# A change to a kernel

A Trainium2 kernel in raw Bass. Each change is traced through the code before it is run; then its result is given, and at the end why.

## The inputs

From the reference program:

~~~python
kernel_name = 'mk_decoder_preln_d1_seqx_r4_d7a339'
~~~

The reference program's inputs, by name, type and shape:

~~~text
x: float32 [8, 256, 512]
ctx_2048: float32 [8, 256, 512]
L0_attn_q_w: float32 [512, 512]
L0_attn_q_b: float32 [512]
L0_attn_k_w: float32 [512, 512]
L0_attn_k_b: float32 [512]
L0_attn_v_w: float32 [512, 512]
L0_attn_v_b: float32 [512]
L0_attn_o_w: float32 [512, 512]
L0_attn_o_b: float32 [512]
L0_xattn_ssm_kernel: float32 [32, 512]
L0_xattn_D: float32 [32]
L0_ffn_gate_weight: float32 [16, 512]
L0_ffn_expert_bias: float32 [16]
L0_ffn_gate_proj: float32 [16, 256, 512]
L0_ffn_up_proj: float32 [16, 256, 512]
L0_ffn_down_proj: float32 [16, 512, 256]
L0_ffn_shared_gate: float32 [256, 512]
L0_ffn_shared_up: float32 [256, 512]
L0_ffn_shared_down: float32 [512, 256]
~~~

## The kernel

This version passes the check below. Parts that the changes do not touch are left out, as marked.

~~~python
from contextlib import ExitStack
import numpy as np
import concourse.bass as bass
from concourse import mybir
F32 = mybir.dt.float32
F32R = mybir.dt.float32r
I32 = mybir.dt.int32
U32 = mybir.dt.uint32
ALU = mybir.AluOpType
ACT = mybir.ActivationFunctionType
AX_X = mybir.AxisListType.X
AX_XY = mybir.AxisListType.XY
P = 128
B, S, D = 8, 256, 512
NT = B * S // P
TPB = S // P
DC = D // P
HEADS, HD = 16, 32
CH, CD = 32, 8
NPAIR = CD * (CD + 1) // 2
GPD = P // HD
NE, I_FF = 16, 256
# ... lines 23 to 30 left out
LN_EPS = 1e-5
# ... lines 32 to 37 left out
def decoder_program(nc, x, ctx2, qwT, kwT, vwT, owT, q_b, k_b, v_b, o_b, ssm, dskip, gateT, ebias,
                    gu_w, dn_w, c_ident, c_block, c_head, c_lt4, c_tri, c_free, c_slotk,
                    c_tok, out):
    with ExitStack() as ctx:
# ... lines 42 to 49 left out
        kpad_d = nc.dram_tensor("kpad_d", (CH, KPAD + 1), F32).ap()
        xs_d = nc.dram_tensor("xs_d", (B * S + SLOT, D + NE), F32).ap()
        PS = ctx.enter_context(nc.psum_tensor("PS", [P, 8, 512], F32))
        X = sb("X", [P, NT, D])
        ident = sb("ident", [P, P])
        nhalf = sb("nhalf", [P, TPB])
# ... lines 56 to 65 left out
        QY, QYr = sb_twice("QY", [P, DC, B, S])
        wstage = QY[:].rearrange("p c b s -> p (c b s)").rearrange("p (w c n) -> p w c n", w=4, c=DC)
# ... lines 68 to 75 left out
        ob = sb1("ob", [P, D])
        block = sb1("block", [P, P])
        headm = sb1("headm", [P, GPD])
        stt = [sb1(f"bn_stat{i}", [P, TPB, 6]) for i in range(2)]
        mv = [sb1(f"mean_var{i}", [P, TPB, 2]) for i in range(2)]
        ve = [sb1(f"var_eps{i}", [P, TPB]) for i in range(2)]
        rs = [sb1(f"rstd{i}", [P, TPB]) for i in range(2)]
        xn = [sb1(f"xn{i}", [P, TPB, D]) for i in range(2)]
# ... lines 84 to 98 left out
        xo = xn[1]
        kpad = prod[0][:].rearrange("p c b n -> p (c b n)")[0:CH, 0:KPAD + 1]
        dsk = sb1("dsk", [CH, 1])
# ... lines 102 to 112 left out
        bn = [sem(f"ln{i}_bn") for i in range(2)]
        mvs = [sem(f"ln{i}_mv") for i in range(2)]
        ves = [sem(f"ln{i}_ve") for i in range(2)]
        rss = [sem(f"ln{i}_rstd") for i in range(2)]
        xns = [sem(f"ln{i}_xn") for i in range(2)]
        trs = [sem(f"ln{i}_transposed") for i in range(2)]
        xT_hi, xT_lo = sem("xT_hi"), sem("xT_lo")
        nqb_done, km_done = sem("nqb_done"), sem("km_done")
        q_ps, q_neg, q_act, qp_done = sem("q_ps"), sem("q_neg"), sem("q_act"), sem("qp_done")
        k_ps, kt_done, k_act, kp_done = sem("k_ps"), sem("kt_done"), sem("k_act"), sem("kp_done")
        v_ps, v_done = sem("v_ps"), sem("v_done")
        kv_ps, kv_done = sem("kv_ps"), sem("kv_done")
        att_ps, dn_done, rd_done, at_done = sem("att_ps"), sem("dn_done"), sem("rd_done"), sem("at_done")
# ... lines 126 to 133 stand in the diff
        def wait_apart(eng, semaphore, value):
            if eng.engine not in passed:
                passed[eng.engine] = sem(f"passed_{len(passed)}")
            eng.wait_ge(semaphore, value)
            eng.sem_inc(passed[eng.engine], 1)
        def load_toeplitz(sp, h, k):
            sp.dma_start(Tz[k][:], bass.AP(tensor=kpad_d.tensor, offset=h * (KPAD + 1), ap=[[1, P], [1, D]])
                         ).then_inc(tz_in[k], 16)
        def load_context(sp, h, k):
            sp.dma_start(C2[k][:], ctx2[h].rearrange("p c b j -> p (c b) j")).then_inc(c2_in[k], 16)
        def products(pool, i, k):
            pool.wait_ge(c2_in[k], 16 * (i + 1))
# ... lines 146 to 149 left out
            nc.gpsimd.tensor_tensor(o[:, :, 0:4 * CD].rearrange("p a (s j) -> p a s j", s=4),
                                    a[:, :, 0:CD].unsqueeze(2).broadcast_to([P, LB, 4, CD]), shifted,
                                    ALU.mult).then_inc(prod_done[k], 1)
            nc.gpsimd.tensor_tensor(o[:, :, 4 * CD:], a[:, :, 0:4], a[:, :, 4:8], ALU.mult).then_inc(prod_done[k], 1)
# ... lines 154 to 157 left out
        def convolve(pe, i, k, chunks=range(DC)):
            pe.wait_ge(prod_done[k], 2 * (i + 1))
            pe.wait_ge(tz_in[k], 16 * (i + 1))
            pe.wait_ge(y_read[k], 2 * i)
            for c in chunks:
                for m in range(c + 1):
                    mm = pe.matmul(PS[:, DC * k + c].rearrange("p (b n) -> p b n", n=YGAP)[:, :, 0:NPAIR],
                                   Tz[k][:, (c - m) * P:(c - m + 1) * P], prod[k][:, m], start=(m == 0), stop=(m == c))
                mm.then_inc(conv_ps[k], 1)
        @block_.sync
        def _(sp):
            def load_x(a, b, i):
                sp.dma_start(X[:, TPB * a:TPB * b], x[a:b].rearrange("b (t p) n -> p (b t) n", p=P)).then_inc(x_in[i], 16)
# ... lines 171 to 179 left out
            sp.dma_start(ob[:], bcast_rows(o_b)).then_inc(consts_in, 16)
# ... lines 181 to 196 left out
            load_context(sp, 2, 0)
            sp.wait_ge(prod_done[1], 2)
            load_context(sp, 3, 1)
            sp.wait_ge(conv_ps[0], DC)
            load_toeplitz(sp, 2, 0)
            sp.wait_ge(prod_done[0], 4)
            load_context(sp, 4, 0)
            sp.wait_ge(conv_ps[1], DC)
            load_toeplitz(sp, 3, 1)
        def rstd(pool, ln, b):
            wait_apart(pool, mvs[ln], TPB * (b + 1))
# ... lines 208 to 213 stand in the diff
            nc.gpsimd.memset(nhalf[:], -0.5).then_inc(memsets, 1)
            nc.gpsimd.memset(v1[:, :, :, P:P + 1], 1.0).then_inc(memsets, 1)
            pool.wait_ge(memsets, 3)
            rstd(pool, 0, 0)
            pool.wait_ge(w_hi, 2)
            nc.gpsimd.tensor_tensor(WL[:, 1], wstage[:, 1], WH[:, 1].bitcast(F32), ALU.subtract).then_inc(ko_lo, 1)
            rstd(pool, 0, 1)
            pool.wait_ge(w_hi, 4)
            nc.gpsimd.tensor_tensor(WL[:, 3], wstage[:, 3], WH[:, 3].bitcast(F32), ALU.subtract).then_inc(ko_lo, 1)
            pool.wait_ge(ssm_in, 32)
            nc.gpsimd.tensor_tensor(kpad[:, P - 1:P], kpad[:, P - 1:P], dsk[:], ALU.add).then_inc(kpad_done, 1)
            wait_apart(pool, kpad_out, 16)
            products(pool, 0, 0)
            with pool.Fori(1, B - 1) as b:
                rstd(pool, 0, b + 1)
                rstd(pool, 1, b - 1)
            pool.wait_ge(qp_done, B)
# ... lines 231 to 237 stand in the diff
                act.wait_ge(w_in[i], 16)
                act.activation(WH[:, i], wstage[:, i], ACT.Copy).then_inc(w_hi, 1)
            def x_hi(b):
                for t in range(TPB):
                    act.wait_ge(trs[0], TPB * b + t + 1)
                    act.activation(xTh[:, :, t * P:(t + 1) * P], PS[:, 6 + t].rearrange("p (c n) -> p c n", c=DC),
                                   ACT.Copy).then_inc(xT_hi, 1)
            def q_evac(b):
                for c in range(DC):
                    act.wait_ge(q_ps, DC * b + 2 * (c // 2) + 2)
                    ps = PS[:, 4 + c // 2, (c % 2) * S:(c % 2 + 1) * S]
                    act.activation(qE[:, c], ps, ACT.Relu, scale=-1.0, bias=nqb[:, c:c + 1]).then_inc(q_neg, 1)
                    act.activation(qR[:, c], ps, ACT.Relu, bias=qb[:, c:c + 1]).then_inc(q_act, 1)
                act.wait_ge(q_neg, DC * (b + 1))
                act.activation(qE[:], qE[:], ACT.Exp, scale=-1.0).then_inc(q_act, 1)
            def k_evac(b):
                for t in range(TPB):
                    act.wait_ge(km_done, TPB * b + t + 1)
                    act.activation(kE[:, t], kE[:, t], ACT.Exp).then_inc(k_act, 1)
            def a_hi(b):
                for t in range(TPB):
# ... lines 259 to 266 stand in the diff
            def step(b, first=False, last=False):
                q_evac(b)
                if not (isinstance(b, int) and b < 2):
                    qy_evac(b - 2)
                k_evac(b)
                if not first:
                    a_hi(b - 1)
                if not last:
                    x_hi(b + 1)
            split_hi(0)
            x_hi(0)
            for i in range(1, 4):
                split_hi(i)
            act.wait_ge(nqb_done, 1)
            step(0, first=True)
            step(1)
            with act.Fori(2, B - 1) as b:
                step(b)
# ... lines 285 to 291 stand in the diff
                for t in range(TPB):
                    if ln == 0:
                        i = b if isinstance(b, int) and b < 2 else 2
                        wait_apart(dve, x_in[i], 32 if i == 0 else 16)
                    else:
                        wait_apart(dve, x1_done, TPB * b + t + 1)
                    dve.bn_stats(stt[ln][:, t], X[:, TPB * b + t]).then_inc(bn[ln], 1)
                    wait_apart(dve, bn[ln], TPB * b + t + 1)
                    dve.bn_aggr(mv[ln][:, t], stt[ln][:, t]).then_inc(mvs[ln], 1)
            def ln_norm(ln, b):
                dve.wait_ge(rss[ln], b + 1)
                dve.wait_ge(trs[ln], TPB * b)
                for t in range(TPB):
                    dve.tensor_scalar(xn[ln][:, t], X[:, TPB * b + t], mv[ln][:, t, 0:1], rs[ln][:, t:t + 1],
                                      ALU.subtract, ALU.mult).then_inc(xns[ln], 1)
            def x_lo(b):
                for t in range(TPB):
                    dve.wait_ge(xT_hi, TPB * b + t + 1)
                    dve.tensor_tensor(xTl[:, :, t * P:(t + 1) * P], PS[:, 6 + t].rearrange("p (c n) -> p c n", c=DC),
                                      xTh[:, :, t * P:(t + 1) * P].bitcast(F32), ALU.subtract).then_inc(xT_lo, 1)
            def qp(b):
                dve.wait_ge(q_act, (DC + 1) * (b + 1))
                dve.tensor_tensor(qpT[:], qE[:], qR[:], ALU.add).then_inc(qp_done, 1)
            def k_bias(b):
                for t in range(TPB):
                    dve.wait_ge(k_ps, TPB * b + t + 1)
                    dve.tensor_tensor(kt[:, t], PS[:, t], kb[:], ALU.add).then_inc(kt_done, 1)
# ... lines 319 to 321 left out
            def k_phi(b):
                for t in range(TPB):
                    dve.wait_ge(k_act, TPB * b + t + 1)
                    dve.scalar_tensor_tensor(out=kp[:, t], in0=kt[:, t], scalar=0.0, in1=kE[:, t], op0=ALU.max,
                                             op1=ALU.add).then_inc(kp_done, 1)
            def v_bias(b):
                for t in range(TPB):
                    dve.wait_ge(v_ps, TPB * b + t + 1)
                    dve.tensor_tensor(v1[:, t, :, 0:P], PS[:, 2 + t].rearrange("p (c n) -> p c n", c=DC),
                                      vb[:].rearrange("p (c n) -> p c n", c=DC), ALU.add).then_inc(v_done, 1)
            def kv_mask(b):
                dve.wait_ge(kv_ps, b + 1)
                for h in range(2):
                    ps = PS[:, 4 + h, 0:2 * (P + 1)].rearrange("p (c n) -> p c n", c=2)
                    dve.tensor_tensor(KV[:, 2 * h:2 * h + 2, 0:P], ps[:, :, 0:P],
                                      block[:].unsqueeze(1).broadcast_to([P, 2, P]), ALU.mult).then_inc(kv_done, 1)
                    dve.tensor_tensor(KV[:, 2 * h:2 * h + 2, P:], ps[:, :, P:P + 1].broadcast_to([P, 2, GPD]),
                                      headm[:].unsqueeze(1).broadcast_to([P, 2, GPD]), ALU.mult).then_inc(kv_done, 1)
            def att_norm(b):
                dve.wait_ge(att_ps, TPB * (b + 1))
                dve.tensor_scalar(dn[:].rearrange("p (k c h) -> p k c h", k=2 * TPB, c=2),
                                  PS[:, 0:2 * TPB, 0:2 * (P + GPD)].rearrange("p k (c n) -> p k c n", c=2)[:, :, :, P:],
                                  ATT_EPS, None, ALU.add).then_inc(dn_done, 1)
# ... lines 345 to 347 left out
                for k in range(2 * TPB):
                    half = at[:].rearrange("p t (k n) -> p (t k) n", k=2)[:, k]
                    dve.tensor_tensor(half.rearrange("p (c h n) -> p c h n", c=2, n=HD),
# ... lines 351 to 353 left out
                                      .broadcast_to([P, 2, GPD, HD]), ALU.mult).then_inc(at_done, 1)
            def a_lo(b):
                for t in range(TPB):
                    dve.wait_ge(aT_hi, TPB * b + t + 1)
                    dve.tensor_tensor(aTl[:, :, t * P:(t + 1) * P], PS[:, 6 + t].rearrange("p (c n) -> p c n", c=DC),
                                      aTh[:, :, t * P:(t + 1) * P].bitcast(F32), ALU.subtract).then_inc(aT_lo, 1)
            def x_add(b):
                for t in range(TPB):
                    dve.wait_ge(o_ps, TPB * b + t + 1)
                    dve.tensor_tensor(xo[:, t], PS[:, 6 + t], ob[:], ALU.add).then_inc(xo_done, 1)
                for t in range(TPB):
                    dve.wait_ge(xo_done, TPB * b + t + 1)
                    dve.tensor_tensor(X[:, TPB * b + t], X[:, TPB * b + t], xo[:, t], ALU.add).then_inc(x1_done, 1)
            def step(b, first=False, last=False):
                if not first:
                    att_norm(b - 1)
                if not last:
                    ln_stats(0, b + 1)
                qp(b)
                if not last:
                    ln_norm(0, b + 1)
# ... lines 375 to 379 left out
                if not first:
                    x_add(b - 1)
# ... lines 382 to 384 left out
                if not first:
                    ln_stats(1, b - 1)
                    if last:
                        att_norm(b)
                    ln_norm(1, b - 1)
            ln_stats(0, 0)
            ln_norm(0, 0)
            def w_lo_part(i):
                dve.wait_ge(w_hi, i + 1)
                dve.tensor_tensor(WL[:, i], wstage[:, i], WH[:, i].bitcast(F32), ALU.subtract).then_inc(w_lo, 1)
            w_lo_part(0)
            x_lo(0)
            dve.wait_ge(consts_in, 16 * 6)
            dve.tensor_scalar(nqb[:], qb[:], -1.0, None, ALU.mult).then_inc(nqb_done, 1)
            w_lo_part(2)
            dve.wait_ge(memsets, 3)
            step(0, first=True)
            step(1)
            with dve.Fori(2, B - 1) as b:
# ... lines 404 to 412 stand in the diff
                for t in tiles:
                    for c in range(DC):
                        last = pe.transpose(PS[:, banks + t, c * P:(c + 1) * P], src[:, t, c * P:(c + 1) * P], ident[:])
                    last.then_inc(done, 1)
            def t1(b):
                pe.wait_ge(xns[0], TPB * (b + 1))
                if not (isinstance(b, int) and b <= 1):
                    pe.wait_ge(xo_done, TPB * (b - 1))
                transpose_tiles(xn[0], 6, trs[0])
            def qproj(b):
                pe.wait_ge(xT_hi, TPB * (b + 1))
# ... lines 424 to 439 left out
            def att_t(b, last=False):
                pe.wait_ge(at_done, 2 * TPB * (b + 1))
                if last:
                    pe.wait_ge(qy_done, TPB * (b - 1))
                    pe.wait_ge(xo_done, TPB * b)
                else:
                    pe.wait_ge(qy_done, TPB * b)
                transpose_tiles(at, 6, aT_ps)
            def oproj(b):
                pe.wait_ge(aT_hi, TPB * (b + 1))
                pe.wait_ge(aT_lo, TPB * (b + 1))
                token_proj(3, aTh, aTl, 6, o_ps)
# ... lines 452 to 468 left out
            def t2(b):
                pe.wait_ge(xns[1], TPB * (b + 1))
                pe.wait_ge(xo_done, TPB * (b + 1))
                pe.wait_ge(xT_lo, TPB * (b + 3) if not isinstance(b, int) else TPB * min(b + 3, B))
                transpose_tiles(xn[1], 6, trs[1])
            def step(b, first=False, last=False):
                qproj(b)
                if not (isinstance(b, int) and b < 2):
# ... lines 477 to 493 left out
            pe.wait_ge(w_hi, 1)
            pe.wait_ge(w_lo, 1)
            step(0, first=True)
            step(1)
            with pe.Fori(2, B - 1) as b:
                step(b)
            step(B - 1, last=True)
            att_t(B - 1, last=True)
            convolve(pe, 0, 0)
            pe.wait_ge(xns[1], TPB * (B - 1))
            pe.wait_ge(kv_done, 4 * B)
# ... lines 505 to 520 stand in the diff
        wl = sb("wl", [P, DC + IC, D], F32R)
        shared_in = sem("shared_in")
        gw = sb("gw", [P, DC, NE])
        gw_hl = sb("gw_hl", [P, DC, 2, NE], F32R)
        zrow = sb("zrow", [P, D + NE])
        gw_in, zero_out = sem("gw_in"), sem("zero_out")
        fixed_hi, fixed_lo = sem("fixed_hi"), sem("fixed_lo")
        def gu_part(w, c):
            return w[:, 2 * c:2 * c + 2].rearrange("p a n -> p (a n)")
        def gu_block(w, c, d):
            return gu_part(w, c).rearrange("p (d n) -> p d n", d=DC)[:, d]
        def gu_row(w, d):
            return w[:, 0:DC].rearrange("p a n -> p (a n)").rearrange("p (c d n) -> p c d n", c=IC, d=DC)[:, :, d]
        st2 = ExitStack()
        def sb2(name, shape, dt=F32):
            return st2.enter_context(nc.sbuf_tensor(name, shape, dt))
        Q2 = [sb2(f"Q2{k}", [P, LB, 2 * CD]) for k in range(2)]
        Y = [sb2(f"Y{k}", [P, LB, 3, YROW]) for k in range(2)]
        term = [sb2(f"term{k}", [P, CD // 2, LB, CD, 2]) for k in range(2)]
        q2_done, term_behind, reduced = sem("q2_done"), sem("term_behind"), sem("reduced")
# ... lines 541 to 547 stand in the diff
                    sp.wait_ge(prod_done[1], 2 * (i + 1))
                    load_context(sp, 2 * i + 3, 1)
                    sp.wait_ge(conv_ps[0], DC * (i + 1))
                    load_toeplitz(sp, 2 * i + 2, 0)
                    if not last:
                        sp.wait_ge(prod_done[0], 2 * (i + 2))
                        load_context(sp, 2 * i + 4, 0)
                    sp.wait_ge(conv_ps[1], DC * (i + 1))
                    load_toeplitz(sp, 2 * i + 3, 1)
                next_heads(1)
                sp.dma_start(gw[:], gateT.rearrange("(c p) n -> p c n", p=P)).then_inc(gw_in, 16)
                sp.dma_start(ws[:, 0:DC].rearrange("p a n -> p (a n)"), gu_w[NE].rearrange("p c n -> p (c n)")
                             ).then_inc(shared_in, 16)
                next_heads(2)
                sp.dma_start(ws[:, DC:], dn_w[NE]).then_inc(shared_in, 16)
                sp.wait_ge(memsets, 4)
                for t in range(SLOT_T):
                    rows = slice(B * S + t * P, B * S + (t + 1) * P)
                    sp.dma_start(xs_d[rows], zrow[:]).then_inc(zero_out, 16)
                    next_heads(3 + t)
                    sp.dma_start(out[rows], zrow[:, 0:D]).then_inc(zero_out, 16)
                with sp.Fori(3 + SLOT_T, CH // 2 - 2) as i:
                    next_heads(i)
# ... lines 571 to 581 stand in the diff
                                            ).then_inc(fixed_lo, 1)
                pool.wait_ge(fixed_hi, 3)
                nc.gpsimd.tensor_tensor(gw_hl[:, :, 1], gw[:], gw_hl[:, :, 0].bitcast(F32), ALU.subtract).then_inc(fixed_lo, 1)
                products(pool, CH // 2 - 1, 1)
                shared_lo(0, 3)
                shared_lo(3, DC + IC)
            @block_.scalar
# ... lines 589 to 594 stand in the diff
                                       QYh[:, :, bass.ds((2 * i + k) * CD, CD)].unsqueeze(2).broadcast_to([P, LB, 2, CD]),
                                       ACT.Copy).then_inc(q2_done, 1)
                        act.wait_ge(conv_ps[k], DC * (i + 1))
                        rows = y_psum(k)[:, :, CD:4 * CD].rearrange("p a (s j) -> p a s j", s=3)
                        act.activation(Y[k][:, :, :, WRAP:], rows, ACT.Copy).then_inc(y_rows[k], 1)
                        act.activation(Y[k][:, :, :, 0:WRAP], rows[:, :, :, CD - WRAP:], ACT.Copy).then_inc(y_rows[k], 1)
                for i in range(4):
                    pair_of_heads(i)
                act.wait_ge(gw_in, 16)
                act.activation(gw_hl[:, :, 0], gw[:], ACT.Copy).then_inc(fixed_hi, 1)
                act.wait_ge(shared_in, 32)
                act.activation(wh[:, 0:DC], ws[:, 0:DC], ACT.Copy).then_inc(fixed_hi, 1)
                pair_of_heads(4)
                act.activation(wh[:, DC:], ws[:, DC:], ACT.Copy).then_inc(fixed_hi, 1)
                with act.Fori(5, CH // 2) as i:
                    pair_of_heads(i)
            @block_.vector
            def _(dve):
                def shifted_by(ap, offset, dims):
                    return bass.AP(tensor=ap.tensor, offset=ap.offset + offset, ap=[ap.ap[0], ap.ap[1]] + dims)
                def terms_ahead(i, k):
                    dve.wait_ge(q2_done, 2 * i + k + 1)
                    dve.wait_ge(y_rows[k], 2 * (i + 1))
                    if not (isinstance(i, int) and i == 0):
                        wait_apart(dve, reduced, 2 * i + k - 1)
                    y, q = y_psum(k), Q2[k][:]
                    t = term[k][:].rearrange("p s a j u -> p a s j u")
                    dve.tensor_tensor(t[:, :, :, :, 0], y[:, :, 0:4 * CD].rearrange("p a (s j) -> p a s j", s=4),
                                      shifted_by(q, 0, [[1, 4], [1, CD]]), ALU.mult).then_inc(y_read[k], 1)
                    half = y[:, :, 4 * CD:NPAIR]
                    dve.tensor_tensor(t[:, :, 3, :, 1].rearrange("p a (t j) -> p a t j", t=2),
                                      half.unsqueeze(2).broadcast_to([P, LB, 2, 4]),
                                      q[:, :, 4:12].rearrange("p a (t j) -> p a t j", t=2), ALU.mult).then_inc(y_read[k], 1)
                def terms_behind(i, k):
                    y, q = Y[k][:].rearrange("p a s n -> p a (s n)"), Q2[k][:]
                    t = term[k][:].rearrange("p s a j u -> p a s j u")
                    dve.tensor_tensor(t[:, :, 0:3, :, 1], shifted_by(y, WRAP - 1, [[YROW - 1, 3], [1, CD]]),
                                      shifted_by(q, CD - 1, [[-1, 3], [1, CD]]), ALU.mult).then_inc(term_behind, 1)
                def reduce(i, k):
                    dve.wait_ge(y_read[k], 2 * (i + 1))
                    wait_apart(dve, term_behind, 2 * i + k + 1)
                    dve.tensor_reduce(QYh[:, :, bass.ds((2 * i + k) * CD, CD)], term[k][:].rearrange("p s a j u -> p a j s u"),
                                      AX_XY, ALU.add).then_inc(reduced, 1)
# ... lines 638 to 644 left out
                with dve.Fori(1, CH // 2) as i:
                    head(i, 0, before=(i - 1, 1))
                    head(i, 1, before=(i, 0))
                reduce(CH // 2 - 1, 1)
            @block_.tensor
            def _(pe):
                with pe.Fori(1, CH // 2) as i:
                    for k in range(2):
                        convolve(pe, i, k)
# ... lines 654 to 664 left out
        def y_shared(g):
            return in_halves(y01, QY, g, 0)
        xTh5, xTl5 = xT(0, 1), xT(1, 1)
        yo = in_halves(y01, QY, 2, 1)
# ... lines 669 to 742 left out
        NPART = IC + 1
        def all_rows_out(eng):
            for k in range(NX):
                wait_apart(eng, xs_out[k], 16 * len(range(k, NT, NX)))
        def bank_chunks(bank):
            return PS[:, bank].rearrange("p (c n) -> p c n", c=DC)
        def tile_columns(i):
            return slice((i % SLOT_T) * P, (i % SLOT_T + 1) * P)
        def expert_part(w, part):
            return gu_part(w, part) if part < IC else w[:, DC:].rearrange("p c n -> p (c n)")
        def expert_of(eng, slot):
# ... lines 754 to 762 stand in the diff
                for i in range(NT):
                    sp.wait_ge(xn3_done, i + 1)
                    sp.dma_start(xs_d[i * P:(i + 1) * P, 0:D], xn3[i % NX]).then_inc(xs_out[i % NX], 16)
                sp.wait_ge(we_done, 1)
                sp.dma_start(xs_d[0:B * S].rearrange("(t p) n -> p t n", p=P)[:, :, D:], WE[:]).then_inc(we_out, 16)
                def load_part(e, part):
                    if part < IC:
                        src = gu_w[bass.ds(e, 1), :, part].rearrange("o p n -> p (o n)")
                    else:
                        src = dn_w[bass.ds(e, 1)].rearrange("o p c n -> p (o c n)")
                    sp.dma_start(expert_part(ws, part), src).then_inc(w_in5[part], 16)
                def store_group(g):
                    for i in range(SLOT_T * g, SLOT_T * (g + 1)):
                        sp.wait_ge(x3_done, i + 1)
                        sp.dma_start(out[i * P:(i + 1) * P], X[:, i]).then_inc(x3_out, 16)
# ... lines 778 to 801 left out
                with sp.Fori(2, NFULL - 1) as s:
                    next_slot(s)
                with sp.Fori(NFULL - 1, NSLOT - 1) as s:
# ... lines 805 to 807 left out
            @block_.gpsimd
            def _(pool):
                def rstd3(i):
                    k = i % 4
                    wait_apart(pool, mv3s, i + 1)
                    nc.gpsimd.tensor_scalar(ve3[k][:], mv3[k][:, 1:2], LN_EPS, None, ALU.add).then_inc(ve3s, 1)
                    pool.wait_ge(ve3s, i + 1)
                    nc.gpsimd.tensor_tensor(rs3[k][:], ve3[k][:], nhalf[:, 0:1], ALU.pow).then_inc(rs3s, 1)
                    wait_apart(pool, rs3s, i + 1)
                    nc.gpsimd.tensor_scalar(nb3[k][:], mv3[k][:, 0:1], rs3[k][:], -1.0, ALU.mult, ALU.mult).then_inc(nb3s, 1)
                def hidden(g, c):
                    wait_apart(pool, up5, IC * g + c + 1)
                    nc.gpsimd.tensor_tensor(hh5[c][:], hh5[c][:], sg5[c][:], ALU.mult).then_inc(hh_done5, 1)
                def hid_lo(g, c):
                    wait_apart(pool, h_hi5, IC * g + c + 1)
                    nc.gpsimd.tensor_tensor(hTl5[:, c], hh5[c][:], hTh5[:, c].bitcast(F32), ALU.subtract).then_inc(h_lo5, 1)
# ... lines 824 to 836 left out
                    nc.gpsimd.tensor_copy(WPOS[:, bass.ds(SLOT_T * s, SLOT_T)].unsqueeze(2), xg[:, :, bass.ds(e + D, 1)]
                                          ).then_inc(wpos_done, 1)
                def scatters(s, first=False):
                    if not first:
                        wait_apart(pool, add_out, 16 * SLOT_T * s)
                    nc.gpsimd.tensor_copy(idy[:], IDX[:, bass.ds(SLOT_T * s, SLOT_T)]).then_inc(idy_done, 1)
                    wait_apart(pool, idy_done, s + 1)
                    for t in range(SLOT_T):
                        wait_apart(pool, yo_done, SLOT_T * (s + NG) + t + 1)
                        nc.gpsimd.indirect_dma_start(out=out, out_offset=bass.IndirectOffsetOnAxis(ap=idy[:, t:t + 1], axis=0),
                                                     in_=yo[:, t], in_offset=None, compute_op=ALU.add).then_inc(add_out, 16)
                def body(s):
# ... lines 849 to 854 stand in the diff
                for g in range(NG - 1):
                    for c in range(IC):
                        hidden(g, c)
                        hid_lo(g, c)
                hidden(NG - 1, 0)
                wait_apart(pool, idx_ready, 1)
                all_rows_out(pool)
                wait_apart(pool, we_out, 16)
                wait_apart(pool, zero_out, 32 * SLOT_T)
                wait_apart(pool, es_done, 2)
                gathers(0, first=True)
                hid_lo(NG - 1, 0)
# ... lines 867 to 875 left out
                with pool.Fori(2, NFULL - 1) as s:
                    body(s)
                with pool.Fori(NFULL - 1, NSLOT - 1) as s:
# ... lines 879 to 884 left out
            @block_.scalar
            def _(act):
                def norm(i):
# ... lines 888 to 892 left out
                    act.activation(xn3[i % NX], X[:, i], ACT.Identity, scale=rs3[k][:], bias=nb3[k][:]).then_inc(xn3_done, 1)
                def x3_hi(i):
                    act.wait_ge(t4_ps, i + 1)
                    act.activation(xT(i // SLOT_T, 0)[:, :, tile_columns(i)], bank_chunks(6 + i % 2), ACT.Copy).then_inc(xT_hi, 1)
# ... lines 897 to 899 left out
                def up(g, c):
                    if g > 0:
                        wait_apart(act, h_lo5, IC * (g - 1) + c + 1)
                    act.activation(hh5[c][:], PS[:, 2 * c + 1], ACT.Copy).then_inc(up5, 1)
                def hid_hi(n, c):
                    act.wait_ge(hh_done5, IC * n + c + 1)
                    act.activation(hTh5[:, c], hh5[c][:], ACT.Copy).then_inc(h_hi5, 1)
                def y_shared_out(g, t):
                    act.wait_ge(y_ps5, SLOT_T * g + t + 1)
                    act.activation(y_shared(g)[:, t], PS[:, 6 + t % 2], ACT.Copy).then_inc(yo_done, 1)
                def w_hi(s, part):
                    wait_apart(act, w_in5[part], 16 * (s + 1))
                    act.activation(expert_part(wh, part), expert_part(ws, part), ACT.Copy).then_inc(w_hi5, 1)
                def x_hi(s, d):
                    act.wait_ge(xT_ps5, DC * s + d + 1)
                    act.activation(xTh5[:, d], PS[:, 4 + d % 2], ACT.Copy).then_inc(xT_hi5, 1)
                def y_out(s, t, first=False):
# ... lines 917 to 920 left out
                    act.activation(yo[:, t], PS[:, 6 + t % 2], ACT.Copy, scale=WPOS[:, bass.ds(SLOT_T * s + t, 1)]
# ... lines 922 to 929 left out
                def body(s, final=False):
                    second = isinstance(s, int) and s == 1
# ... lines 932 to 969 left out
                body(1)
                with act.Fori(2, NFULL - 1) as s:
                    body(s)
                with act.Fori(NFULL - 1, NSLOT - 1) as s:
                    with act.If(s < last):
                        body(s)
                body(last, final=True)
                silu(last + NG, 1)
                hid_hi(last + NG, 1)
                for t in range(SLOT_T):
                    y_out(last, t)
# ... lines 981 to 986 stand in the diff
                        mm = pe.transpose(PS[:, 4 + i % 2, c * P:(c + 1) * P], QY[:, c, i // TPB, (i % TPB) * P:(i % TPB + 1) * P],
                                          ident[:])
                    mm.then_inc(t3_ps, 1)
                def t4(i):
                    pe.wait_ge(xn3_done, i + 1)
                    if i >= 2:
                        pe.wait_ge(xT_lo, i - 1)
                    for c in range(DC):
                        mm = pe.transpose(PS[:, 6 + i % 2, c * P:(c + 1) * P], xn3[i % NX][:, c * P:(c + 1) * P], ident[:])
                    mm.then_inc(t4_ps, 1)
                def router(i):
# ... lines 998 to 1043 left out
                def x_transposed(s, d):
                    if d == 0:
                        pe.wait_ge(xg_in, 16 * SLOT_T * (s + 1))
                    if not (isinstance(s, int) and s == 0 and d < 2):
# ... lines 1048 to 1058 left out
                def body(s, final=False):
                    for d in range(DC):
                        slot_gate_up(s, 0, d)
                    if not (isinstance(s, int) and s == 0):
# ... lines 1063 to 1102 left out
                with pe.Fori(2, NFULL - 1) as s:
                    body(s)
                with pe.Fori(NFULL - 1, NSLOT - 1) as s:
# ... lines 1106 to 1111 left out
            @block_.vector
            def _(dve):
                def x2(i):
                    dve.wait_ge(t3_ps, i + 1)
                    dve.tensor_tensor(X[:, i], X[:, i], PS[:, 4 + i % 2], ALU.add).then_inc(x2_done, 1)
                    wait_apart(dve, x2_done, i + 1)
                    dve.bn_stats(bst3[i % 4][:], X[:, i]).then_inc(bn3, 1)
# ... lines 1119 to 1121 left out
                    dve.bn_aggr(mv3[i % 4][:], bst3[i % 4][:]).then_inc(mv3s, 1)
                def x3_lo(i):
                    dve.wait_ge(xT_hi, i + 1)
                    dve.tensor_tensor(xT(i // SLOT_T, 1)[:, :, tile_columns(i)], bank_chunks(6 + i % 2),
                                      xT(i // SLOT_T, 0)[:, :, tile_columns(i)].bitcast(F32), ALU.subtract).then_inc(xT_lo, 1)
# ... lines 1127 to 1144 left out
                def reduce(o, a):
                    link(dve.tensor_reduce(o, a, AX_X, ALU.add))
                dve.wait_ge(rt_ps, NT)
                dve.tensor_reduce(LG[:], PS[:, 3].rearrange("p (t a e) -> p t e a", t=NT, a=2), AX_X, ALU.add).then_inc(lg_done, 1)
                dve.wait_ge(r_in, 16 * 6)
                dve.wait_ge(score_done, 1)
                tt(BI[:], SC[:], eb[:].unsqueeze(1).broadcast_to([P, NT, NE]), ALU.add)
# ... lines 1152 to 1158 left out
                tt(GS[:], g_a[:], g_b[:], ALU.add)
# ... lines 1160 to 1164 left out
                tt(g_eq[:].rearrange("p t g h -> p t (g h)"), g_eq[:].rearrange("p t g h -> p t (g h)"),
                   lt4[:].rearrange("p g h -> p (g h)").unsqueeze(1).broadcast_to([P, NT, 16]), ALU.mult)
                tt(g_gt[:], g_gt[:], g_eq[:], ALU.add)
                reduce(g_a[:], g_gt[:].rearrange("p t g h -> p (t g) h"))
                link(dve.tensor_scalar(g_b[:], g_a[:], 1.5, None, ALU.is_lt))
                link(dve.tensor_scalar(g_c[:], g_b[:], BIG, -BIG, ALU.mult, ALU.add))
                mquad = MB[:].rearrange("p t (g k) -> p (t g) k", k=4)
                tt(mquad, quad, g_b[:].unsqueeze(2).broadcast_to([P, NT * 4, 4]), ALU.mult)
                tt(mquad, mquad, g_c[:].unsqueeze(2).broadcast_to([P, NT * 4, 4]), ALU.add)
# ... lines 1174 to 1185 left out
                tt(OT[:, :, 0:2], OH[:, :, 0:2], OH[:, :, 2:4], ALU.add)
                dve.tensor_tensor(SEL[:], OT[:, :, 0], OT[:, :, 1], ALU.add).then_inc(sel_done, 1)
                dve.wait_ge(sel_done, 1)
                tt(SM[:], SC[:], SEL[:], ALU.mult)
                reduce(dsum[:], SM[:])
                link(dve.tensor_scalar(dsum[:], dsum[:], 1e-20, None, ALU.add))
                link(dve.reciprocal(drec[:], dsum[:]))
                dve.scalar_tensor_tensor(out=WE[:], in0=SM[:], scalar=2.5, in1=drec[:].unsqueeze(2).broadcast_to([P, NT, NE]),
                                         op0=ALU.mult, op1=ALU.mult).then_inc(we_done, 1)
# ... lines 1195 to 1197 left out
                while k < NT:
                    nxt = acc[n % 2]
                    post(dve.tensor_copy(nxt[:, 0:k], cur[:, 0:k]))
                    tt(nxt[:, k:], cur[:, k:], cur[:, 0:NT - k], ALU.add)
# ... lines 1202 to 1205 left out
                tt_post(POS[:], cur[:], TOT[:], ALU.subtract)
                cur, k, n = NS, 1, 0
                while k < NE:
                    nxt = se[n % 2]
                    post(dve.tensor_copy(nxt[:, 0:k], cur[:, 0:k]))
                    tt(nxt[:, k:], cur[:, k:], cur[:, 0:NE - k], ALU.add)
                    cur, k, n = nxt, 2 * k, n + 1
                ends = cur
                tt(base[:], ends[:], NS[:], ALU.subtract)
                link(dve.tensor_scalar(base[:], base[:], float(SLOT), None, ALU.mult))
                tt(POS[:], POS[:], base[:].unsqueeze(1).broadcast_to([P, NT, NE]), ALU.add)
                tt(POS[:].rearrange("p t e -> p (t e)"), POS[:].rearrange("p t e -> p (t e)"), PS[:, 4, 0:NT * NE], ALU.add)
                tt(OT, OH, POS[:].unsqueeze(2).broadcast_to([P, NT, TOPK, NE]), ALU.mult)
# ... lines 1219 to 1224 left out
                tt_post(TOKV[:], tok[:, 0:NT].unsqueeze(2).broadcast_to([P, NT, TOPK]), LOW[:], ALU.subtract)
                link(dve.tensor_scalar(LOWI[:], DI[:], P - 1, None, ALU.bitwise_and))
                link(dve.tensor_copy(LOW[:], LOWI[:]))
                def one_hots(t):
# ... lines 1229 to 1233 left out
                    for r in range(TOPK):
                        dve.tensor_scalar(colhot[p][:, r], free[:, 0:NCOL], HIF[:, t, r:r + 1], TOKV[:, t, r:r + 1],
                                          ALU.is_equal, ALU.mult).then_inc(col_hot, 1)
# ... lines 1237 to 1242 left out
                link(dve.tensor_scalar(LAST[:], ends[:, NE - 1:NE], -1.0, None, ALU.add))
                dve.tensor_scalar(MORE[:], LAST[:], -float(NFULL - 1), None, ALU.add).then_inc(es_done, 1)
# ... lines 1245 to 1247 left out
                dve.tensor_tensor(IDX[:].rearrange("p (s t) -> p s t", t=SLOT_T), PS[:, 5, 0:NCOL].rearrange("p (s t) -> p s t", t=SLOT_T),
                                  tok[:, NT:].unsqueeze(1).broadcast_to([P, NSLOT, SLOT_T]), ALU.add).then_inc(idx_ready, 1)
                def w_lo(s, part):
                    dve.wait_ge(w_hi5, NPART * s + part + 1)
                    dve.tensor_tensor(expert_part(wl, part), expert_part(ws, part), expert_part(wh, part).bitcast(F32),
                                      ALU.subtract).then_inc(w_lo5, 1)
                def x_lo(s, d):
                    dve.wait_ge(xT_hi5, DC * s + d + 1)
                    dve.tensor_tensor(xTl5[:, d], PS[:, 4 + d % 2], xTh5[:, d].bitcast(F32), ALU.subtract).then_inc(xT_lo5, 1)
                def hidden(s, c):
                    wait_apart(dve, h_lo5, IC * (s + NG) + c - 1)
                    dve.wait_ge(silu5, IC * (s + NG) + c + 1)
                    dve.tensor_tensor(hh5[c][:], PS[:, 2 * c + 1], sg5[c][:], ALU.mult).then_inc(hh_done5, 1)
                def hid_lo(s, c):
                    dve.wait_ge(h_hi5, IC * (s + NG) + c + 1)
                    dve.tensor_tensor(hTl5[:, c], hh5[c][:], hTh5[:, c].bitcast(F32), ALU.subtract).then_inc(h_lo5, 1)
                def add_shared(g):
                    for t in range(SLOT_T):
                        wait_apart(dve, yo_done, SLOT_T * g + t + 1)
                        dve.tensor_tensor(X[:, SLOT_T * g + t], X[:, SLOT_T * g + t], y_shared(g)[:, t], ALU.add).then_inc(x3_done, 1)
# ... lines 1268 to 1289 left out
                hidden(0, 0)
                hid_lo(0, 0)
                w_lo(0, 2)
                w_lo(1, 0)
                for d in range(DC):
                    x_lo(1, d)
                body(1, added=NG - 1)
                with dve.Fori(2, NFULL - 1) as s:
                    body(s)
                with dve.Fori(NFULL - 1, NSLOT - 1) as s:
                    with dve.If(s < last):
                        body(s)
# ... lines 1302 to 1307 stand in the diff
def lay_out(x, ctx_2048, L0_attn_q_w, L0_attn_q_b, L0_attn_k_w, L0_attn_k_b, L0_attn_v_w, L0_attn_v_b,
            L0_attn_o_w, L0_attn_o_b, L0_xattn_ssm_kernel, L0_xattn_D, L0_ffn_gate_weight, L0_ffn_expert_bias,
            L0_ffn_gate_proj, L0_ffn_up_proj, L0_ffn_down_proj, L0_ffn_shared_gate, L0_ffn_shared_up,
            L0_ffn_shared_down):
    f = np.ascontiguousarray
    c = np.asarray(ctx_2048).reshape(B, CH, CD, DC, P)[..., ::-1].transpose(1, 4, 3, 0, 2)
    c = np.concatenate([c, c], axis=-1)
    g = np.concatenate([np.asarray(L0_ffn_gate_proj), np.asarray(L0_ffn_shared_gate)[None]])
    u = np.concatenate([np.asarray(L0_ffn_up_proj), np.asarray(L0_ffn_shared_up)[None]])
    d = np.concatenate([np.asarray(L0_ffn_down_proj), np.asarray(L0_ffn_shared_down)[None]])
    gu = np.stack([g, u], axis=1).reshape(NE + 1, 2, IC, P, DC, P).transpose(0, 5, 2, 4, 1, 3)
    gu = gu.reshape(NE + 1, P, IC, DC * 2 * P)
# ... lines 1320 to 1327 left out
        np.eye(P, dtype=np.float32),
# ... lines 1329 to 1351 left out
~~~

## The check

Each version is built for the chip and then run in the instruction-level simulator with its race detector on. The run must end, and the outputs must be finite and agree with the reference within bounds. A version can fail by a data race, a semaphore race, a deadlock, NaN or inf, wrong values, a read of memory that it has not written, or a refusal by the build. The simulator fills memory that was never written with NaN and refuses most reads of bytes that still belong to an earlier tile.

## Change 1, to the kernel above

~~~diff
--- before.py
+++ after.py
@@ -126,8 +126,8 @@
         aT_ps, aT_hi, aT_lo = sem("aT_ps"), sem("aT_hi"), sem("aT_lo")
         o_ps, xo_done, x1_done = sem("o_ps"), sem("xo_done"), sem("x1_done")
         qy_done = sem("qy_done")
-        block1 = nc.Block()
-        block_ = block1.__enter__()
+        whole = nc.Block()
+        block_ = whole.__enter__()
         def bcast_rows(v):
             return bass.AP(tensor=v.tensor, offset=0, ap=[[0, P], [1, D]])
         passed = {}
@@ -208,6 +208,11 @@
             nc.gpsimd.tensor_scalar(ve[ln][:], mv[ln][:, :, 1], LN_EPS, None, ALU.add).then_inc(ves[ln], 1)
             pool.wait_ge(ves[ln], b + 1)
             nc.gpsimd.tensor_tensor(rs[ln][:], ve[ln][:], nhalf[:], ALU.pow).then_inc(rss[ln], 1)
+        def rstd_last(pool, t):
+            wait_apart(pool, mvs[1], TPB * (B - 1) + t + 1)
+            nc.gpsimd.tensor_scalar(ve[1][:, t:t + 1], mv[1][:, t:t + 1, 1], LN_EPS, None, ALU.add).then_inc(ves[1], 1)
+            pool.wait_ge(ves[1], B + t)
+            nc.gpsimd.tensor_tensor(rs[1][:, t:t + 1], ve[1][:, t:t + 1], nhalf[:, 0:1], ALU.pow).then_inc(rss[1], 1)
         @block_.gpsimd
         def _(pool):
             nc.gpsimd.memset(kpad[:], 0.0).then_inc(memsets, 1)
@@ -231,7 +236,8 @@
             products(pool, 0, 1)
             rstd(pool, 1, B - 2)
             products(pool, 1, 0)
-            rstd(pool, 1, B - 1)
+            for t in range(TPB):
+                rstd_last(pool, t)
         @block_.scalar
         def _(act):
             def split_hi(i):
@@ -259,8 +265,8 @@
                     act.wait_ge(aT_ps, TPB * b + t + 1)
                     act.activation(aTh[:, :, t * P:(t + 1) * P], PS[:, 6 + t].rearrange("p (c n) -> p c n", c=DC),
                                    ACT.Copy).then_inc(aT_hi, 1)
-            def qy_evac(b, banks=(6, 7)):
-                for t in range(TPB):
+            def qy_evac(b, banks=(6, 7), tiles=range(TPB)):
+                for t in tiles:
                     wait_apart(act, trs[1], TPB * b + t + 1)
                     act.activation(QY[:, :, b, t * P:(t + 1) * P], PS[:, banks[t]].rearrange("p (c n) -> p c n", c=DC),
                                    ACT.Copy).then_inc(qy_done, 1)
@@ -285,7 +291,7 @@
             step(B - 1, last=True)
             a_hi(B - 1)
             qy_evac(B - 2, banks=(4, 5))
-            qy_evac(B - 1, banks=(7, 7))
+            qy_evac(B - 1, tiles=(0,))
         @block_.vector
         def _(dve):
             def ln_stats(ln, b):
@@ -404,9 +410,21 @@
                 step(b)
             step(B - 1, last=True)
             a_lo(B - 1)
-            x_add(B - 1)
-            ln_stats(1, B - 1)
-            ln_norm(1, B - 1)
+            for t in range(TPB):
+                dve.tensor_tensor(X[:, TPB * (B - 1) + t], X[:, TPB * (B - 1) + t], ob[:], ALU.add).then_inc(xo_done, 1)
+            for t in range(TPB):
+                i = TPB * (B - 1) + t
+                dve.wait_ge(xo_done, i + 1)
+                dve.wait_ge(o_ps, i + 1)
+                dve.tensor_tensor(X[:, i], X[:, i], PS[:, 6 + t], ALU.add).then_inc(x1_done, 1)
+                wait_apart(dve, x1_done, i + 1)
+                dve.bn_stats(stt[1][:, t], X[:, i]).then_inc(bn[1], 1)
+                wait_apart(dve, bn[1], i + 1)
+                dve.bn_aggr(mv[1][:, t], stt[1][:, t]).then_inc(mvs[1], 1)
+                dve.wait_ge(rss[1], B + t)
+                dve.wait_ge(trs[1], TPB * (B - 1))
+                dve.tensor_scalar(xn[1][:, t], X[:, i], mv[1][:, t, 0:1], rs[1][:, t:t + 1],
+                                  ALU.subtract, ALU.mult).then_inc(xns[1], 1)
         @block_.tensor
         def _(pe):
             def transpose_tiles(src, banks, done, tiles=range(TPB)):
@@ -505,16 +523,13 @@
             transpose_tiles(xn[1], 4, trs[1])
             oproj(B - 1)
             pe.wait_ge(qy_done, TPB * (B - 1))
-            pe.wait_ge(xo_done, TPB * (B - 1) + 1)
-            convolve(pe, 0, 1, range(DC - 1))
-            pe.wait_ge(xns[1], TPB * B)
-            pe.wait_ge(xo_done, TPB * B)
-            transpose_tiles(xn[1], 7, trs[1], tiles=(0,))
-            pe.wait_ge(qy_done, TPB * (B - 1) + 1)
-            transpose_tiles(xn[1], 6, trs[1], tiles=(1,))
-            pe.wait_ge(qy_done, TPB * B)
-            convolve(pe, 0, 1, (DC - 1,))
-        block1.__exit__(None, None, None)
+            convolve(pe, 0, 1, (0, 1))
+            for t in range(TPB):
+                pe.wait_ge(xns[1], TPB * (B - 1) + t + 1)
+                pe.wait_ge(x1_done, TPB * (B - 1) + t + 1)
+                transpose_tiles(xn[1], 6, trs[1], tiles=(t,))
+                pe.wait_ge(qy_done, TPB * (B - 1) + t + 1)
+                convolve(pe, 0, 1, (2 + t,))
         st1.close()
         ws = sb("ws", [P, DC + IC, D])
         wh = sb("wh", [P, DC + IC, D], F32R)
@@ -541,7 +556,7 @@
         QYh = QY[:].rearrange("p c b s -> p (c b) s")
         def y_psum(k):
             return PS[:, DC * k:DC * (k + 1)].rearrange("p c (b n) -> p (c b) n", n=YGAP)
-        with nc.Block() as block_:
+        if True:
             @block_.sync
             def _(sp):
                 def next_heads(i, last=False):
@@ -571,11 +586,12 @@
                 next_heads(CH // 2 - 2, last=True)
             @block_.gpsimd
             def _(pool):
-                nc.gpsimd.memset(zrow[:], 0.0).then_inc(memsets, 1)
                 def pair_of_heads(i):
                     products(pool, i, 1)
                     products(pool, i + 1, 0)
-                with pool.Fori(1, CH // 2 - 1) as i:
+                pair_of_heads(1)
+                nc.gpsimd.memset(zrow[:], 0.0).then_inc(memsets, 1)
+                with pool.Fori(2, CH // 2 - 1) as i:
                     pair_of_heads(i)
                 def shared_lo(a, b):
                     nc.gpsimd.tensor_tensor(wl[:, a:b], ws[:, a:b], wh[:, a:b].bitcast(F32), ALU.subtract
@@ -589,6 +605,10 @@
             def _(act):
                 def pair_of_heads(i):
                     for k in range(2):
+                        if isinstance(i, int) and i == 0 and k == 1:
+                            wait_apart(act, trs[1], TPB * B)
+                            act.activation(QY[:, :, B - 1, P:], PS[:, 7].rearrange("p (c n) -> p c n", c=DC),
+                                           ACT.Copy).then_inc(qy_done, 1)
                         if not (isinstance(i, int) and i == 0):
                             wait_apart(act, term_behind, 2 * i + k - 1)
                         act.activation(Q2[k][:].rearrange("p a (t j) -> p a t j", t=2),
@@ -754,9 +774,10 @@
             return eng.value_load(ES[0:1, bass.ds(slot, 1)], min_val=0, max_val=NE - 1)
         def last_slot(eng):
             return eng.value_load(MORE[0:1, 0:1], min_val=0, max_val=NSLOT - NFULL) + (NFULL - 1)
-        with nc.Block() as block_:
+        if True:
             @block_.sync
             def _(sp):
+                sp.wait_ge(reduced, CH)
                 sp.dma_start(eb[:], bass.AP(tensor=ebias.tensor, offset=0, ap=[[0, P], [1, NE]])).then_inc(r_in, 16)
                 for dst, src in ((lt4, c_lt4), (tri, c_tri), (free, c_free), (slotk, c_slotk), (tok, c_tok)):
                     sp.dma_start(dst[:], src).then_inc(r_in, 16)
@@ -849,6 +870,7 @@
                     weights(s)
                     gathers(s + 1)
                     scatters(s - 1)
+                wait_apart(pool, reduced, CH)
                 nc.gpsimd.memset(ones[:], 1.0).then_inc(memsets, 1)
                 for i in range(NT):
                     rstd3(i)
@@ -981,6 +1003,8 @@
             @block_.tensor
             def _(pe):
                 def t3(i):
+                    if i == 0:
+                        pe.wait_ge(reduced, CH)
                     if i >= 2:
                         pe.wait_ge(x2_done, i - 1)
                     for c in range(DC):
@@ -1302,6 +1326,7 @@
                 body(last, final=True)
                 hidden(last, 1)
                 hid_lo(last, 1)
+        whole.__exit__(None, None, None)
 _NAMES = ["x", "ctx2", "qwT", "kwT", "vwT", "owT", "q_b", "k_b", "v_b", "o_b", "ssm", "dskip", "gateT", "ebias",
           "gu_w", "dn_w", "c_ident", "c_block", "c_head", "c_lt4", "c_tri", "c_free", "c_slotk",
           "c_tok"]
~~~

### Trace

1. The hunks, in order.
 - `block1` becomes `whole`, a block kept open for the whole program.
 - `rstd_last(pool, t)` is added: `mvs[1]`, `ves[1]`, `rss[1]`, one column of `ve[1]` and `rs[1]`.
 - Pool calls it for both tiles in place of `rstd(pool, 1, B - 1)`.
 - `qy_evac` gets `tiles`; the last call becomes `tiles=(0,)`, reading bank 6.
 - DVE's tail: `ob` is added into X first, then per tile the o-projection, statistics and norm.
 - PE's tail: convolve chunks 0,1 (banks 4,5), then per tile a transpose into bank 6+t and chunk 2+t; the exit of block 1 goes.
 - The second and third `nc.Block()` become `if True:`.
 - The `zrow` memset moves behind `pair_of_heads(1)`.
 - ACT evacuates tile 1 of the last batch from bank 7 inside `pair_of_heads(0)`, k=1.
 - Phase three: waits `reduced >= CH` on sync, pool and PE.
 - `whole.__exit__` at the end.

2. Pool counts. `rstd(pool, 1, b)` runs for b=0..6, so `ves[1]` and `rss[1]` stand at 7. `rstd_last` t=0 waits `mvs[1] >= 15`, raises `ves[1]` to 8 and waits `B + t` = 8; t=1 waits 16 and 9. DVE waits `rss[1] >= B + t`, 8 then 9. The counts match. The operands are SBUF fp32 slices, `[P,1]` against `nhalf[:, 0:1]`; the shapes agree.

3. DVE tail. X tiles 14 and 15 get `ob`, raising `xo_done` to 15 and 16. For tile 14 DVE waits `xo_done >= 15` and `o_ps >= 15`, adds bank 6, and raises `x1_done` to 15. `bn_stats` waits on it, `bn_aggr` waits on `bn[1]`, and the norm gets `mv` through Pool's `rss[1]`. Does the earlier rise of `xo_done` mislead a reader? The printed `att_t(B - 1, last=True)` waits for `TPB * b` = 14, which the last `x_add(6)` gives. `xn[1]` is overwritten only after `trs[1] >= 14`, the transposes of batch 6. This part closes.

4. PE tail and banks. `qy_done >= 14` frees banks 4 and 5 for chunks 0 and 1. For t=0, `x1_done >= 15` says DVE has read bank 6; the transpose writes it; `qy_done >= 15` says ACT has read it; chunk 2 then writes bank 6. For t=1 the same holds in bank 7 with 16 and 16. `conv_ps[1]` reaches 4. No two engines meet in a bank here.

5. Can the tail deadlock? PE needs `qy_done >= 16`. ACT raises it in `pair_of_heads(0)` at k=1, after `trs[1] >= 16`. Before that, at k=0, ACT waits `conv_ps[0] >= 4`, given by `convolve(pe, 0, 0)`, which PE issued before `oproj(B - 1)`. `trs[1] = 16` needs DVE's `xns[1] = 16`, which needs Pool's `rss[1] = 9`; Pool issues `products(pool, 1, 0)` first, which by its printed wait needs `c2_in[0] >= 32`, loaded by sync after `prod_done[0] >= 2`. Its other waits are left out. No printed cycle.

6. Data of head 0 without the barrier. `Q2[0]` for i=0 reads `QYh[:, :, bass.ds(0, 8)]`, where `QYh` is `p c b s -> p (c b) s`. So it reads s=0..7 for all c and all b, batch 7 included. Head 1 reads s=8..15. Tile 1 (s=128..255) is first needed by head 16, so writing tile 1 late is correct in value. Who writes batch 7, s=0..7? `qy_evac(B - 1, tiles=(0,))` does: `act.activation(QY[:, :, b, t * P:(t + 1) * P], ...)` with b=7, t=0, raising `qy_done` to 15.

7. What stands between that write and the read? Both are ACT instructions. After `qy_evac(B - 1, tiles=(0,))` ACT goes directly to `pair_of_heads(0)`. At i=0, k=0, the new `if` is false (k is 0), and `if not (isinstance(i, int) and i == 0)` is false as well. The next instruction is `act.activation(Q2[k]..., QYh[...])`. The only wait near it, `act.wait_ge(conv_ps[k], DC * (i + 1))`, comes behind the read. ACT never waits on `qy_done`. Formerly the exit of block 1 stood between the two.

8. Does queue order on ACT cover a read after a write? The Trainium skill's VectorE page says the drain does not make a same-engine read after write safe, and it extends the stale read to a ScalarE accumulator output used as the next operation's `scale`. It gives the semaphore as a cure. For a plain ACT tensor read straight behind an ACT write it states no measurement. The kernel itself treats the case as needing a wait: `act.wait_ge(q_neg, DC * (b + 1))` stands before the Exp that reads the `qE` ACT has just written. DVE waits on its own `x1_done`, `bn`, `sel_done` and even `reduced` before rewriting `term`; Pool waits on its own `ves` and `idy_done`. The Q2[0] read is thus a real byte overlap (all four c of b=7, s=0..7) with nothing but issue order between the accesses.

9. Does another path order it indirectly? The wait inside `qy_evac` is on `trs[1] >= 15` and precedes the write. PE waits on `qy_done >= 15`, but ACT takes nothing from PE after that until k=1. There is no path before Q2[0].

10. Reused SBUF after `st1.close()`. The `ws` loads follow `next_heads(1)`, which waits `conv_ps[1] >= 8`, so PE is past its whole tail and with it `xns[1] = 16` and `qy_done = 16`. The `zrow` memset follows `products(pool, 2, 0)`; its conv_ps wait is in left-out lines. `Q2[0]`, `Y[0]` and `term[0]` are written while `xn[1][:, 1]`, `mv[1]` and `rs[1]` may be live; whether they overlap depends on allocation lines left out, so this stays open.

11. Phase three. `reduced` totals 32 = CH. Sync, Pool and PE wait for it. ACT's normalisation uses `rs3` and `nb3`, produced by Pool behind its wait; DVE follows its own last `reduce`, and `x2` waits `t3_ps`. Banks 4 and 5, rewritten by `t3`, were last read by ACT and DVE before `reduced` reached 32. `memsets` becomes 4 at `zrow` and 5 at `ones`, unchanged in order.

12. Weighing. Counts, banks and the later phases hold. The fault found is step 7: ACT reads QY of batch 7, s=0..7, directly behind its own write, with no semaphore, on every schedule. A detector that requires completion order on one engine, as the kernel's self-waits suggest, should report it as a data race. The open reuse in step 10 would give the same class. The remaining doubt is whether ACT's own order is accepted. The forecast is a data race.

Verdict before the run: it fails with a data race (chance of passing: 35 in 100).

### Result

The version failed with a data race.

~~~text
RaceCondition: Single-core race (core 0)
READ(QY) without proper synchronization with prior op WRITE(QY) which is Activation instruction #139, but this READ is only synchronized with Activation instructions through #138.
Prior Instruction I-353 : ACT Activation out=[dt.float32@QY_set+1792:[[8192, 128], [2048, 4], [1, 128]]] in=[dt.float32@PS_set+3072:[[4096, 128], [1, 512]], 0, 1, 0] func=ActivationFunctionType.Copy  update:S[qy_done]++1
Current Instruction I-1696 : ACT Activation out=[dt.float32@Q20_set:[[512, 128], [1, 512]]] in=[dt.float32@QY_set:[[8192, 128], [256, 32], [0, 2], [1, 8]], 0, 1, 0] func=ActivationFunctionType.Copy  update:S[q2_done]++1
~~~

## Trying a fix

Step 7 of the trace found this fault. Instruction #139 is the write by `qy_evac(B - 1, tiles=(0,))` that updates `qy_done`; the `Q20_set` read covers its s=0..7 and is ordered only through #138. A wait for `qy_done` at 15 must stand between them.

~~~diff
--- before.py
+++ after.py
@@ -293,4 +293,5 @@
             qy_evac(B - 2, banks=(4, 5))
             qy_evac(B - 1, tiles=(0,))
+            wait_apart(act, qy_done, TPB * (B - 1) + 1)
         @block_.vector
         def _(dve):
~~~

ACT now passes into `pair_of_heads(0)` only with `qy_done` at 15, so the `Q2[0]` read follows the write. The 16th increment is issued behind this wait, and the wait needs nothing but ACT's own write, so no cycle arises. Tile 1 of the last batch is covered by PE's wait for 16 through `conv_ps[1]`. The risk left is SBUF reused after `st1.close()`, whose layout rests on left-out lines. A pass is somewhat likelier than not. Chance of passing: 66 in 100.

The patched version passed the check.

The run confirms the cause and shows no second fault in the simulator; the patched version was not run on a chip. The patch cures the fault: `qy_done` at 15 is raised by the write itself. It gives up only the chance for ACT to start the `Q2[0]` activation before that write has completed, and the merged block stays. The run tells nothing of the left-out allocation lines beyond reporting no race there.

## Why change 1 failed

The rule that decides the case is that issue order on ACT does not make a written operand ready. It comes from the checker's message, and the code's own `act.wait_ge(q_neg, DC * (b + 1))` matches it. Before the change, the end of `block1` stood between the evacuation and the second block.

Harm on a chip is not shown by these runs, which were made in the simulator. The Trainium skill's VectorE page reports measured stale same-engine reads on DVE and for a ScalarE accumulator output used as `scale`, and adds that AWS's compiler treats a same-engine read after write as needing a semaphore.

The trace in hindsight. The forecast was right. Step 7 decided it, with step 6's overlap. Step 9's "ACT takes nothing from PE after that until k=1" holds only for what PE issues after its wait for `qy_done >= 15`. At k=0 ACT does wait `conv_ps[0] >= 4`, but PE issued that convolution earlier, and the wait follows the `Q2[0]` read, so the conclusion stands. Step 5's "loaded by sync after `prod_done[0] >= 2`" rests on a left-out line before `load_context(sp, 2, 0)`. The result settles step 12's doubt for the checker: ACT's queue order is not accepted. Step 10's reuse after `st1.close()` is unchanged in the patched version, and no run reports a fault there; its allocation lines are left out.

To carry over. When a change merges two blocks, look at the last writes before the old boundary and the first reads after it, including pairs on one engine, and find in front of each overlapping read a semaphore wait, directly or through another engine, or an explicit drain or barrier, that covers the writer's completion. The same search is owed to ACT, DVE and Pool compute writes after the boundary that overlap earlier reads or writes.
